# A change to a kernel

A Trainium2 kernel in raw Bass. Each change is traced through the code before it is run; then its result is given, and at the end why.

## The inputs

The reference program's inputs, by name, type and shape:

~~~text
L0_attn_x: float32 [16, 512, 256]
L0_attn_c_attn_w: float32 [768, 256]
L0_attn_c_attn_b: float32 [768]
L0_attn_q2l_w: float32 [32, 16]
L0_attn_q2l_b: float32 [32]
L0_attn_kv2l_w: float32 [32, 16]
L0_attn_kv2l_b: float32 [32]
L0_attn_l2o_w: float32 [16, 32]
L0_attn_l2o_b: float32 [16]
L0_attn_wqk_w: float32 [32, 32]
L0_attn_wqk_b: float32 [32]
L0_attn_cproj_w: float32 [256, 256]
L0_attn_cproj_b: float32 [256]
L0_ffn_wg: float32 [64, 256]
L0_ffn_shared_w1: float32 [1536, 256]
L0_ffn_shared_w2: float32 [256, 768]
L0_ffn_expert_w1: float32 [64, 1536, 256]
L0_ffn_expert_w2: float32 [64, 256, 768]
~~~

## The kernel

This version passes the check below. Parts that the changes do not touch are left out, as marked.

~~~python
from contextlib import ExitStack
import numpy as np
import concourse.bass as bass
from concourse import mybir
ALU = mybir.AluOpType
ACT = mybir.ActivationFunctionType
AX = mybir.AxisListType
F32 = mybir.dt.float32
BF16 = mybir.dt.bfloat16
I32 = mybir.dt.int32
P = 128
BATCH, SEQ, C = 16, 512, 256
TOK = BATCH * SEQ
CC = C // P
E, TOPK, CAP, F = 64, 8, 160, 768
FC = F // P
BLK = 512
# ... lines 18 to 21 left out
GRP = 4
NG = E // GRP
TAIL = CAP - P
NH, HD, L = 16, 16, 32
EPS = 1e-5
FLT_EPS = float(np.finfo(np.float32).eps)
def need(eng, sem, value):
    if isinstance(value, int) and value <= 0:
        return
    eng.wait_ge(sem, value)
class Steps:
    def __init__(self, eng, sem):
        self.eng, self.sem, self.base, self.n = eng, sem, 0, 0
    def step(self, instruction):
        instruction.then_inc(self.sem, 1)
        self.n += 1
    def settle(self):
        need(self.eng, self.sem, self.base + self.n)
    def settle_on(self, cell):
        self.settle()
# ... lines 42 to 48 left out
def rsqrt_refined(dve, st, out, var, std, tmp):
    for step in (lambda: dve.reciprocal(out[:], std[:]),
# ... lines 51 to 55 left out
        st.settle()
# ... lines 57 to 77 left out
def token_major(dram, i):
    return dram[bass.ds(i * BLK, BLK), :].rearrange("(t p) n -> p t n", p=P)
def ffn_dense(nc, tag, src, acc, xtab, cumtab, cend_dram, a):
    FR = mybir.dt.float32r
    with ExitStack() as ctx:
# ... lines 83 to 93 left out
        xin = [sb(f"xin{b}", [P, TPB, C]) for b in range(2)]
# ... lines 95 to 137 left out
        const_in = sem("const_in")
# ... lines 139 to 141 left out
        x_in = [sem(f"x_in{b}") for b in range(2)]
# ... lines 143 to 150 left out
        ln_ready = sem("ln_ready")
# ... lines 152 to 166 left out
        N_CONST = 3
        with nc.Block() as block:
            @block.sync
            def _(sp):
                def load_x(b):
                    need(sp, ln_ready, b.i - 1)
                    sp.dma_start(xin[b.odd][:], token_major(src, b.i)).then_inc(x_in[b.odd], 16)
                load_x(Blk(0, 0))
                sp.dma_start(ident[:], a["ident"]).then_inc(first_in, 16)
                sp.dma_start(w1, a["sw1"]).then_inc(first_in, 16)
                load_x(Blk(0, 1))
                for dst, s in ((wg_sb, a["wg"]), (tri_f, a["tri"]), (w2, a["sw2"])):
                    sp.dma_start(dst[:], s).then_inc(const_in, 16)
# ... lines 180 to 183 left out
                def keep_xln(b):
                    sp.wait_ge(ln_ready, b.i + 1)
                    sp.dma_start(token_major(xtab, b.i)[:, :, 0:C], xln[b.odd][:]).then_inc(tables_kept[b.odd], 16)
                def keep_route(b):
                    sp.wait_ge(route_ready, b.i + 1)
                    sp.dma_start(token_major(xtab, b.i)[:, :, C:ROW], gates_out[b.odd][:]).then_inc(tables_kept[b.odd], 16)
# ... lines 190 to 192 left out
                def keep_out(b):
                    sp.wait_ge(out_ready, 2 * b.i + 2)
                    sp.dma_start(token_major(acc, b.i), xout[b.odd][:]).then_inc(out_kept[b.odd], 16)
# ... lines 196 to 198 left out
                def turn(b, more):
                    need(sp, out_ready, 2 * (b.i - 1))
                    sp.dma_start(xres[b.odd][:], token_major(src, b.i)).then_inc(xres_in[b.odd], 16)
                    if more >= 2:
                        load_x(b.plus(2))
# ... lines 204 to 221 left out
            def _(pe):
                def turn_x(b):
                    pe.wait_ge(ln_ready, b.i + 1)
# ... lines 225 to 270 left out
                pe.wait_ge(const_in, 16 * N_CONST)
# ... lines 272 to 287 left out
            def _(act):
                def std_of(b):
                    act.wait_ge(var_ready, b.i + 1)
                    act.activation(std[:], varp[:], ACT.Sqrt).then_inc(std_ready, 1)
# ... lines 292 to 305 left out
                std_of(Blk(0, 0))
# ... lines 307 to 310 left out
                std_of(Blk(0, 1))
                exps(Blk(0, 0))
                def turn(b, more):
# ... lines 314 to 323 left out
                    if more >= 2:
                        std_of(b.plus(2))
                pairs_loop(nc, act, NBLK, turn)
            @block.vector
            def _(dve):
                st = Steps(dve, vec)
                st.step(dve.memset(carry[:], 0.0))
                def ln_stats(b):
                    dve.wait_ge(x_in[b.odd], 16 * (b.pair + 1))
                    for t in range(TPB):
                        st.step(dve.bn_stats(stats[:, t, :], xin[b.odd][:, t, :]))
                    st.settle_on(unused[:])
                    for t in range(TPB):
                        st.step(dve.bn_aggr(mv[:, t, :], stats[:, t, :]))
                    st.settle()
                    need(dve, std_ready, b.i)
                    dve.tensor_scalar(varp[:], mv[:, :, 1], EPS, None, ALU.add).then_inc(var_ready, 1)
                def ln_apply(b):
# ... lines 342 to 345 left out
                    for t in range(TPB):
                        last = dve.tensor_scalar(xln[b.odd][:, t, :], xin[b.odd][:, t, :], mv[:, t, 0:1],
# ... lines 348 to 350 left out
                    last.then_inc(ln_ready, 1)
# ... lines 352 to 357 left out
                def route_a(b):
# ... lines 359 to 361 left out
                    st.settle()
                    dve.tensor_tensor(zlog[:], lg, bc(negmax[:], E), ALU.add).then_inc(logits_read, 1)
                def route_b(b):
                    dve.wait_ge(ez_ready, b.i + 1)
                    st.step(dve.tensor_reduce(esum[:], ez[:], AX.X, ALU.add))
                    st.settle()
                    st.step(dve.reciprocal(rsum[:], esum[:]))
                    st.settle()
# ... lines 370 to 373 left out
                    st.settle()
                def route_c(b):
# ... lines 376 to 378 left out
                    st.settle()
# ... lines 380 to 382 left out
                    st.settle()
                    st.step(dve.reciprocal(trec[:], tclip[:]))
                    st.settle()
                    st.step(dve.tensor_scalar(thalf[:], trec[:], 0.5, None, ALU.mult))
                    st.settle()
                    st.step(dve.tensor_tensor(gscaled[:], gate[:], bc(thalf[:], E), ALU.mult))
                    st.settle()
                    dve.tensor_tensor(gates_out[b.odd][:], gscaled[:], mask[:], ALU.mult).then_inc(route_ready, 1)
                def cum_out(b):
                    dve.wait_ge(cum_ready, b.i + 1)
                    st.settle()
                    st.step(dve.tensor_scalar(cum_sb[b.odd][:], side[1][0:E, :], carry[:], None, ALU.add))
                    st.settle()
# ... lines 396 to 412 left out
                ln_stats(Blk(0, 0))
                ln_apply(Blk(0, 0))
                ln_stats(Blk(0, 1))
# ... lines 416 to 419 left out
                dve.wait_ge(const_in, 16 * N_CONST)
# ... lines 421 to 426 left out
                def turn(b, more):
# ... lines 428 to 441 left out
                    if more >= 2:
                        ln_stats(b.plus(2))
# ... lines 444 to 449 left out
def ffn_routed(nc, tag, acc, xtab, cumtab, cend_dram, a):
# ... lines 451 to 453 left out
    with ExitStack() as ctx:
# ... lines 455 to 495 left out
        const_in = sem("const_in")
# ... lines 497 to 500 left out
        held = sem("held")
# ... lines 502 to 518 left out
        N_CONST = 4 + GRP
# ... lines 520 to 531 left out
        with nc.Block() as block:
            @block.sync
            def _(sp):
                sp.dma_start(slot[:], a["slot"]).then_inc(const_in, 16)
                sp.dma_start(erow[:], a["erow"]).then_inc(const_in, 16)
                sp.dma_start(cend_all[:, 0:2 * GRP, :],
                             cend_dram[0:2 * GRP, :].unsqueeze(0).to_broadcast([P, 2 * GRP, NT])).then_inc(const_in, 16)
                for k in range(GRP):
                    rows = cend_dram.rearrange("(g k) t -> k g t", k=GRP)[k].unsqueeze(0)
                    sp.dma_start(cend_tail[TAIL * k:TAIL * (k + 1), :, :],
                                 rows.to_broadcast([TAIL, NG, NT])).then_inc(const_in, 16)
                sp.dma_start(ident[:], a["ident"]).then_inc(const_in, 16)
# ... lines 544 to 556 left out
            def _(pool):
                st = Steps(pool, held)
                def settle():
                    st.settle()
                    st.step(pool.tensor_tensor(unused[:, 0:1], unused[:, 1:2], unused[:, 2:3], ALU.add))
                pool.memset(unused[:], 0.0).then_inc(unused_set, 1)
                pool.wait_ge(unused_set, 1)
                def gather_cum(g):
                    pool.wait_ge(cum_idx_ready, g + 1)
                    need(pool, token_ready, g)
                    settle()
# ... lines 568 to 571 left out
                def gather_x(g):
# ... lines 573 to 575 left out
                    settle()
# ... lines 577 to 580 left out
                def add_y(g, k):
# ... lines 582 to 585 left out
                    settle()
# ... lines 587 to 602 left out
            def _(pe):
# ... lines 604 to 648 left out
                pe.wait_ge(const_in, 16 * N_CONST)
# ... lines 650 to 708 left out
            def _(dve):
                st = Steps(dve, vec)
                def tiles_of(g):
# ... lines 712 to 716 left out
                    st.settle()
                    st.step(dve.tensor_reduce(tile_of[:], ended[:], AX.X, ALU.add))
                    st.settle()
# ... lines 720 to 723 left out
                def tokens_of(g):
# ... lines 725 to 727 left out
                    st.settle()
                    st.step(dve.tensor_reduce(count[:], below[:], AX.X, ALU.add))
                    st.step(dve.tensor_scalar(pad[:], tile_of[:], float(NT), slot[:, CH:CH + 1], ALU.is_ge, ALU.mult))
                    st.settle()
                    st.step(dve.scalar_tensor_tensor(token0[:], tile_of[:], float(P), count[:], ALU.mult, ALU.add))
                    st.settle()
# ... lines 734 to 776 left out
                dve.wait_ge(const_in, 16 * N_CONST)
# ... lines 778 to 802 left out
STACK = 3 * L
SHIFT = STACK + 2
# ... lines 805 to 832 left out
def attention(nc, tag, src, dst, a):
    scale = float(np.float32(L ** -0.5))
    FR = mybir.dt.float32r
    with ExitStack() as ctx:
# ... lines 837 to 862 left out
        bvb = sb("bvb", [P, 2, P])
        kvbb = sb("kvbb", [L, P])
# ... lines 865 to 867 left out
        xin = sb("xin", [P, TPB, C])
# ... lines 869 to 878 left out
        stacks = sb("stacks", [SHIFT, NH - 4, 2, BLK], FR)
        stacks3 = [sb(f"stacks3_{b}", [SHIFT, 4, 2, BLK], FR) for b in range(2)]
# ... lines 881 to 904 left out
        const_in = sem("const_in")
        set_up = sem("set_up")
        set_mm = sem("set_mm")
        x_in = sem("x_in")
# ... lines 909 to 915 left out
        held = sem("held")
        rstd_ready = sem("rstd_ready")
        ln_ready = sem("ln_ready")
# ... lines 919 to 921 left out
        back_ready = sem("back_ready")
        back_act = sem("back_act")
        back_dve = sem("back_dve")
        split_ready = sem("split_ready")
        rotq_ready = sem("rotq_ready")
        rotk_ready = sem("rotk_ready")
        hi_ready = sem("hi_ready")
        smax_ready = sem("smax_ready")
        smax_read = sem("smax_read")
        neg_ready = sem("neg_ready")
        m_ready = sem("m_ready")
        score_ready = sem("score_ready")
        exp_ready = sem("exp_ready")
        pv_ready = sem("pv_ready")
        o_out = sem("o_out")
        xres_ready = sem("xres_ready")
        N_CONST = 17
        items = [x for slot in SLOTS for x in slot if x[0] != "max"]
        front = [x for x in items if x not in BACK]
        assert len(items) % 2 == 0 and [x for x in items if x in BACK] == BACK
        assert items[-2:] == front[-2:] and not any(name in BY_SCALAR for name, _ in items[-2:])
        NFA, NFD = read_before(front, len(front), True), read_before(front, len(front), False)
        NBA, NBD = read_before(BACK, len(BACK), True), read_before(BACK, len(BACK), False)
        def slot_items(k, with_front, with_back):
            return [x for x in SLOTS[k] if x[0] != "max" and (with_back if x in BACK else with_front)]
        def slot_heads(k):
            return [h for name, h in SLOTS[k] if name == "max"]
        def slot_order(k, with_front, with_back):
            here = slot_items(k, with_front, with_back)
            groups = [("max", (h, g)) for h in slot_heads(k) if with_front for g in range(len(GROUPS))]
            both = [x for pair in zip(here[1:], groups) for x in pair]
            return here[:1] + both + here[1 + len(groups):] + groups[max(len(here) - 1, 0):]
        def bank_of(item):
            return work[items.index(item) % 2]
        def before(item, with_front, with_back):
            at = items.index(item)
            earlier = [x for x in items[at % 2:at:2] if (with_back if x in BACK else with_front)]
            return earlier[-1] if earlier else None
        def wait_ready(eng, i, item):
            if item in BACK:
                eng.wait_ge(back_ready, len(BACK) * i + BACK.index(item) + 1)
            else:
                eng.wait_ge(front_ready, len(front) * i + front.index(item) + 1)
        def taken_by(item):
            scalar = item[0] in BY_SCALAR
            if item in BACK:
                return (back_act, NBA, read_before(BACK, BACK.index(item) + 1, True)) if scalar else \
                       (back_dve, NBD, read_before(BACK, BACK.index(item) + 1, False))
            return (front_act, NFA, read_before(front, front.index(item) + 1, True)) if scalar else \
                   (front_dve, NFD, read_before(front, front.index(item) + 1, False))
        def wait_taken(eng, i, item):
            s, per, place = taken_by(item)
            eng.wait_ge(s, per * i + place)
        max_order = [h for slot in SLOTS for name, h in slot if name == "max"]
        MAX_AT = {h: n for n, h in enumerate(max_order)}
        assert len(GROUPS) * NH % 2 == 0
        def group_tiles(g):
            return [(t, sum((x + 1) * P for x in GROUPS[g] if x < t)) for t in GROUPS[g]]
        def smax_bank(h, g):
            return smax[(len(GROUPS) * MAX_AT[h] + g) % 2]
        def stacked(b, h):
            return stacks[:, h, :, :] if h < NH - 4 else stacks3[b.odd][:, h - (NH - 4), :, :]
        def turns_of(c):
            at = CHUNKS.index(c)
            return at % 2, CHUNKS[at - 2]
# ... lines 987 to 992 stand in the diff
                                (cos, a["cos"]), (sin, a["sin"]), (kv8, a["kv8"]), (l2o8, a["l2o8"]),
                                (bmask, a["bmask"]), (wv, a["wv"]), (bv, a["bv"]), (kvb, a["kvb"]),
                                (wp, a["wp"])):
                    sp.dma_start(dst_[:], s).then_inc(const_in, 16)
                    n += 1
# ... lines 998 to 1006 stand in the diff
                    need(sp, score_ready, 3 * (NH * (b.i - (2 if c == 3 else 1)) + 4 * c + 4))
                    for h in range(4):
                        rows = slice(L * h, L * (h + 1))
                        for r, (k_part, q_part) in enumerate(((K_HI, Q_HI), (K_LO, Q_HI), (K_HI, Q_LO))):
                            sp.dma_start(stacked(b, 4 * c + h)[L * r:L * (r + 1), :, :].bitcast(F32),
                                         parts[own][rows, k_part:q_part + 1:q_part - k_part, :].bitcast(F32))\
                                .then_inc(stack_in[c], 16)
                def shift(b):
                    sp.wait_ge(m_ready, b.i + 1)
                    for r, part in ((STACK, m_hi), (STACK + 1, m_lo)):
                        sp.dma_start(stacks[r:r + 1, :, 1, :].bitcast(F32), part[0:NH - 4, :].bitcast(F32))\
                            .then_inc(shift_in, 16)
                        sp.dma_start(stacks3[b.odd][r:r + 1, :, 1, :].bitcast(F32), part[NH - 4:NH, :].bitcast(F32))\
                            .then_inc(shift_in, 16)
# ... lines 1021 to 1027 stand in the diff
                shift(Blk(0, 0))
                def turn(b, more):
                    i = b.i
                    if more >= 2:
                        load_x(i + 2)
                    if more:
                        stack(b.plus(1), CHUNKS[0])
                    if not isinstance(i, int) or i > 0:
                        keep_out(i - 1)
                    sp.dma_start(xres[:], token_major(src, i)).then_inc(xres_in, 16)
                    if more:
                        for c in CHUNKS[1:]:
                            stack(b.plus(1), c)
                        shift(b.plus(1))
                pairs_loop(nc, sp, BATCH, turn)
                keep_out(BATCH - 1)
                sp.wait_ge(out_kept, 16 * BATCH)
            @block.tensor
            def _(pe):
                def to_bank(i, item, with_front, with_back):
                    turn_i = i + 1 if item in BACK else i - 1
                    x = before(item, with_front, with_back)
                    if x:
                        wait_taken(pe, turn_i + (-1 if x in BACK else 1), x)
                    else:
                        need(pe, front_dve, NFD * (turn_i + 1) - 1 + items.index(item) % 2)
                    return bank_of(item)
                def front_item(i, item, with_back):
                    name, c = item
                    if name == "xT" and c == 0:
                        pe.wait_ge(ln_ready, i + 1)
                    if (name, c) == ("q", 0):
                        wait_taken(pe, i, ("xT", CC - 1))
                    if (name, c) == ("latq", CHUNKS[0]):
                        wait_taken(pe, i, ("q", CC - 1))
                    if (name, c) == ("latk", CHUNKS[0]):
                        wait_taken(pe, i, ("k", CC - 1))
                    if name == "qk":
                        pe.wait_ge(rotq_ready, HC * i + CHUNKS.index(c) + 1)
                    w = to_bank(i, item, True, with_back)
                    if name == "xT":
                        for t in range(TPB):
                            last = pe.transpose(w[:, t * P:(t + 1) * P], xln[:, t, c * P:(c + 1) * P], ident[:])
                    elif name in ("q", "k"):
                        o = (C if name == "k" else 0) + c * P
                        for h in range(CC):
                            last = pe.matmul(w[:], wqk_in[:, h, o:o + P], xT[:, h, :],
                                             start=(h == 0), stop=(h == CC - 1))
                    elif name == "v":
                        for t in range(2):
                            tok = (2 * c + t) * P
                            for h in range(CC):
                                last = pe.matmul(w[:, t * C:(t + 1) * C], xT[:, h, tok:tok + P], wvp[:, h, :],
                                                 start=(h == 0), stop=(h == CC - 1))
                    elif name == "qk":
                        last = pe.matmul(w[:], qk_w[:], rotq[:], start=True, stop=True)
                    else:
                        lw, x = (latq_w, qT) if "q" in name[3:4] else (latk_w, kT)
                        last = pe.matmul(w[:], lw[:, c % 2, int(name.endswith("_s")), :], x[:, c // 2, :],
                                         start=True, stop=True)
                    last.then_inc(front_ready, 1)
                def max_group(b, h, g):
                    if h % 4 == 0 and g == 0:
                        pe.wait_ge(stack_in[h // 4], 16 * 12 * (b.i + 1))
                    if h == 4 * CHUNKS[0] and g == 0:
                        need(pe, m_ready, b.i)
                    need(pe, smax_read, len(GROUPS) * (NH * b.i + MAX_AT[h]) + g - 1)
                    s, st_ = smax_bank(h, g), stacked(b, h)
                    for t, o in group_tiles(g):
                        pe.matmul(s[:, o:o + (t + 1) * P], st_[0:STACK, 1, t * P:(t + 1) * P],
                                  st_[0:STACK, 0, 0:(t + 1) * P], start=True, stop=False)
# ... lines 1099 to 1105 left out
                    last.then_inc(neg_ready, 1)
                def scores(b, h, kt):
                    x = NH * b.i + h
                    if h == 0 and kt == 0:
                        pe.wait_ge(shift_in, 64 * (b.i + 1))
                    st_ = stacked(b, h)
                    s, o = (score[kt], 0) if kt < 3 else (score[2], BLK - 2 * P)
                    if kt < 3:
                        need(pe, exp_ready, 3 * (x - 1) + kt + 1)
                    pe.matmul(s[:, o:o + BLK - kt * P], st_[:, 0, kt * P:(kt + 1) * P], st_[:, 1, kt * P:BLK],
                              start=True, stop=False)
                    last = pe.matmul(s[:, o:o + P], ident_b[:], masks[:, 1, :], start=False, stop=True)
                    if kt != 2:
                        last.then_inc(score_ready, 1)
                def weighted(i, h, kt):
                    x = NH * i + h
                    if kt < 3:
                        pe.wait_ge(exp_ready, 3 * x + kt + 1)
                    if kt == 0:
                        if h == 0:
                            wait_taken(pe, i, ("v", 1))
                            need(pe, o_out, HC * i)
                        elif h % 4 == 0:
                            pe.wait_ge(o_out, HC * i + h // 4)
                    q = L * (h % 4)
                    last = pe.matmul(obank[q:q + L, kt * P:BLK], v[:, kt, h, :],
                                     prob[h % 2][:, PO[kt]:PO[kt] + BLK - kt * P],
                                     start=(kt == 0), stop=(kt == TPB - 1))
                    if kt == TPB - 1:
                        last.then_inc(pv_ready, 1)
                def back_item(i, item, w):
                    name, c = item
                    if name == "o":
                        pe.wait_ge(o_out, HC * i + c + 1)
                        for t in range(TPB):
                            last = pe.transpose(w[:, t * P:(t + 1) * P], o_sb[:, c, t * P:(t + 1) * P], ident[:])
                    elif name == "yT":
                        if c == 0:
                            wait_taken(pe, i, ("o", HC - 1))
                        for t in range(TPB):
                            last = pe.transpose(w[:, t * P:(t + 1) * P], ytok[:, t, c * P:(c + 1) * P], ident[:])
                    else:
                        if c == 0:
                            wait_taken(pe, i, ("yT", CC - 1))
                        for t in range(2):
                            tok = (2 * c + t) * P
                            for h in range(CC):
                                last = pe.matmul(w[:, t * C:(t + 1) * C], yT[:, h, tok:tok + P], wp[:, h, :],
                                                 start=(h == 0), stop=(h == CC - 1))
                    last.then_inc(back_ready, 1)
                pe.wait_ge(const_in, 16 * (N_CONST + 1))
                pe.matmul(work[0][:, 0:P], kv8[:], l2o8[:], start=True, stop=True).then_inc(set_mm, 1)
                pe.wait_ge(set_up, 1)
                for h in range(CC):
                    for g in range(2):
                        pe.matmul(work[1][:, h * C + g * P:h * C + (g + 1) * P], wv[:, g, h * P:(h + 1) * P],
                                  at8[:], start=True, stop=True)
                for g in range(2):
                    pe.matmul(score[0][:, g * P:(g + 1) * P], bvb[:, g, :], at8[:], start=True, stop=False)
                    last = pe.matmul(score[0][:, g * P:(g + 1) * P], kvbb[:], l2o8[:], start=False, stop=True)
                last.then_inc(set_mm, 1)
                pe.wait_ge(set_up, 2)
                for k in range(len(SLOTS)):
                    for x in slot_order(k, True, False):
                        if x[0] == "max":
                            max_group(Blk(0, 0), *x[1])
# ... lines 1172 to 1177 stand in the diff
                    def banked(item):
                        if item in BACK:
                            back_item(i - 1, item, to_bank(i - 1, item, with_front, with_back))
                        else:
                            front_item(i + 1, item, with_back)
                    def to_take(x):
                        if x[0] == "max":
                            max_group(b.plus(1), *x[1])
                        else:
                            banked(x)
                    for item in slot_items(0, with_front, with_back):
                        banked(item)
                    for h in range(NH):
                        taken = slot_order(h + 1, with_front, with_back)
                        early = len(taken) // 2 if taken and all(x[0] == "max" for x in taken) and len(taken) > 3 else 0
                        for own, n in mixed(TPB, early):
                            if own:
                                scores(b, h, n)
                            else:
                                to_take(taken[n])
                        for own, n in mixed(TPB if h else 0, len(taken) - early):
                            if own:
                                weighted(i, h - 1, n)
                            else:
                                to_take(taken[n + early])
                    weighted(i, NH - 1, 0)
                    if more:
                        turn_maxima(i + 1)
                    for kt in range(1, TPB):
                        weighted(i, NH - 1, kt)
                    for item in slot_items(NH + 1, with_front, with_back):
                        banked(item)
                pairs_loop(nc, pe, BATCH, turn)
                wait_taken(pe, BATCH - 2, BACK[-1])
                for item in BACK:
                    if before(item, False, True):
                        wait_taken(pe, BATCH - 1, before(item, False, True))
                    back_item(BATCH - 1, item, bank_of(item))
            @block.scalar
            def _(act):
                def std_of(i):
                    act.wait_ge(var_ready, i + 1)
                    act.activation(std[:], varp[:], ACT.Sqrt).then_inc(std_ready, 1)
                def take(i, item):
                    name, c = item
                    if name == "qk":
                        own, before_ = turns_of(c)
                        need(act, stack_in[before_], 16 * 12 * (i + (CHUNKS.index(c) >= 2)))
                        act.wait_ge(rotk_ready, HC * i + CHUNKS.index(c) + 1)
                        act.activation(parts[own][:, K_HI, :], rotk[:], ACT.Copy).then_inc(hi_ready, 1)
                        wait_ready(act, i, item)
                        act.activation(parts[own][:, Q_HI, :], bank_of(item)[:], ACT.Identity, bias=cols[:, 8:9])\
                           .then_inc(hi_ready, 1)
                    if name not in BY_SCALAR:
                        return
                    wait_ready(act, i, item)
                    w = bank_of(item)
                    if name == "xT":
                        act.activation(xT[:, c, :], w[:], ACT.Copy).then_inc(front_act, 1)
                    elif name == "q":
                        act.activation(qT[:, c, :], w[:], ACT.Identity, bias=cols[:, c:c + 1]).then_inc(front_act, 1)
                    elif name == "k":
                        act.activation(kT[:, c, :], w[:], ACT.Identity, bias=cols[:, 2 + c:3 + c])\
                           .then_inc(front_act, 1)
                    else:
                        act.activation(yT[:, c, :], w[:], ACT.Copy).then_inc(back_act, 1)
                def exps(i, h):
                    x = NH * i + h
                    need(act, pv_ready, x - 1)
                    for j, width in ((0, BLK), (1, BLK - P), (2, BLK - P)):
                        act.wait_ge(score_ready, 3 * x + j + 1)
                        act.activation(prob[h % 2][:, PO[j]:PO[j] + width], score[j][:, 0:width], ACT.Exp,
                                       scale=scale).then_inc(exp_ready, 1)
                def o_take(i, c):
                    act.wait_ge(pv_ready, NH * i + 4 * c + 4)
# ... lines 1253 to 1263 stand in the diff
                        for item in slot_items(k, more > 0, not isinstance(i, int) or i > 0):
                            take(i - 1 if item in BACK else i + 1, item)
                    banked(0)
                    for h in range(NH):
                        if h % 4 == 1 and h > 4:
                            o_take(i, h // 4 - 1)
                        exps(i, h)
                        banked(h + 1)
                        if h == 3 and more >= 2:
                            std_of(i + 2)
                    o_take(i, HC - 1)
                    banked(NH + 1)
                pairs_loop(nc, act, BATCH, turn)
                for item in BACK:
                    take(BATCH - 1, item)
            @block.gpsimd
            def _(pool):
                st = Steps(pool, held)
                def ln_apply(i):
                    pool.wait_ge(rstd_ready, i + 1)
                    need(pool, front_act, (i - 1) * NFA + 2)
                    st.settle()
                    st.step(pool.tensor_tensor(cell[:, 0:1], cell[:, 1:2], cell[:, 2:3], ALU.add))
                    for t in range(TPB):
                        last = pool.tensor_scalar(xln[:, t, :], xin[:, t, :], mv[:, t, 0:1],
                                                  rstd[:, t:t + 1], ALU.subtract, ALU.mult)
                    last.then_inc(ln_ready, 1)
                def between(i, item):
                    name, c = item
                    n = CHUNKS.index(c) if name in ("latq_s", "latk_s", "qk") else None
                    if name == "latq_s":
                        wait_taken(pool, i, item)
                        if n:
                            wait_ready(pool, i, ("qk", CHUNKS[n - 1]))
                        else:
                            need(pool, front_ready, len(front) * (i - 1) + front.index(("qk", CHUNKS[-1])) + 1)
                        pool.tensor_tensor(rotq[:], rot["latq"][:], rot["latq_s"][:], ALU.add).then_inc(rotq_ready, 1)
                    elif name == "latk_s":
                        wait_taken(pool, i, item)
                        need(pool, split_ready, HC * i + n)
                        pool.tensor_tensor(rotk[:], rot["latk"][:], rot["latk_s"][:], ALU.add).then_inc(rotk_ready, 1)
                    elif name == "qk":
                        p_ = parts[turns_of(c)[0]]
                        wait_taken(pool, i, item)
                        pool.tensor_tensor(p_[:, K_LO, :], rotk[:], p_[:, K_HI, :].bitcast(F32), ALU.subtract)\
                            .then_inc(split_ready, 1)
                def turn(b, more):
                    for k in range(len(SLOTS)):
                        if more:
                            for item in slot_items(k, True, False):
                                between(b.i + 1, item)
                        if k == 5 and more >= 2:
                            ln_apply(b.i + 2)
                    pool.wait_ge(xres_in, 16 * (b.i + 1))
# ... lines 1318 to 1328 stand in the diff
                st = Steps(dve, vec)
                def ln_stats(i):
                    dve.wait_ge(x_in, 16 * (i + 1))
                    for t in range(TPB):
                        st.step(dve.bn_stats(stats[:, t, :], xin[:, t, :]))
                    need(dve, ln_ready, i)
                    st.settle_on(unused[:])
                    for t in range(TPB):
                        st.step(dve.bn_aggr(mv[:, t, :], stats[:, t, :]))
                    st.settle()
                    need(dve, std_ready, i)
                    dve.tensor_scalar(varp[:], mv[:, :, 1], EPS, None, ALU.add).then_inc(var_ready, 1)
                def ln_scale(i):
                    dve.wait_ge(std_ready, i + 1)
                    rsqrt_refined(dve, st, rstd, varp, std, newton)
                    dve.memset(unused[:], 0.0).then_inc(rstd_ready, 1)
                def take(i, item):
                    name, c = item
                    if name in BY_SCALAR:
                        return
                    wait_ready(dve, i, item)
                    w = bank_of(item)
                    if name == "v":
                        if c == 0:
                            need(dve, pv_ready, NH * i)
                        dve.tensor_tensor(v[:, 2 * c:2 * c + 2, :, 0:HD],
                                          w[:].rearrange("p (t h d) -> p t h d", t=2, h=NH),
                                          vbias[:].rearrange("p (h d) -> p h d", h=NH).unsqueeze(1)
                                          .to_broadcast([P, 2, NH, HD]), ALU.add).then_inc(front_dve, 1)
                    elif name == "o":
                        heads = w[:].rearrange("p (t h l) -> p t h l", t=TPB, h=4)
                        need(dve, back_dve, NBD * i + c)
                        st.step(dve.reciprocal(orec[:], heads[:, :, :, HD]))
                        st.settle()
                        dve.tensor_tensor(ytok[:, :, c * 64:(c + 1) * 64].rearrange("p t (h d) -> p t h d", h=4),
                                          heads[:, :, :, 0:HD], orec[:].unsqueeze(3).to_broadcast([P, TPB, 4, HD]),
                                          ALU.mult).then_inc(back_dve, 1)
                    elif name == "proj":
                        if c == 0:
                            dve.wait_ge(xres_ready, i + 1)
                            need(dve, out_kept, 16 * i)
                        dve.tensor_tensor(xout[:, 2 * c:2 * c + 2, :], w[:].rearrange("p (t n) -> p t n", t=2),
                                          xres[:, 2 * c:2 * c + 2, :], ALU.add).then_inc(back_dve, 1)
                    elif name == "qk":
                        p_ = parts[turns_of(c)[0]]
                        dve.wait_ge(hi_ready, 2 * (HC * i + CHUNKS.index(c)) + 2)
                        dve.scalar_tensor_tensor(p_[:, Q_LO, :], w[:], cols[:, 8:9], p_[:, Q_HI, :].bitcast(F32),
                                                 ALU.add, ALU.subtract).then_inc(front_dve, 1)
                    else:
                        is_q, swapped = name[3] == "q", name.endswith("_s")
                        bias = cols[:, (4 if is_q else 6) + swapped:(5 if is_q else 7) + swapped]
                        need(dve, rotq_ready if is_q else rotk_ready, HC * i + CHUNKS.index(c))
                        dve.scalar_tensor_tensor(rot[name][:], w[:], bias, sin[:] if swapped else cos[:],
                                                 ALU.add, ALU.mult).then_inc(front_dve, 1)
                def slot_takes(i_front, i_back, k, with_front, with_back):
                    for x in slot_order(k, with_front, with_back):
                        if x[0] == "max":
                            maxima(i_front, *x[1])
                        else:
                            take(i_back if x in BACK else i_front, x)
                def maxima(i, h, g):
                    dve.wait_ge(smax_ready, len(GROUPS) * (NH * i + MAX_AT[h]) + g + 1)
                    if MAX_AT[h] == 0 and g == 0:
                        need(dve, neg_ready, i)
                    for t, o in group_tiles(g):
                        last = dve.tensor_reduce(negmax[:, t, h:h + 1], smax_bank(h, g)[:, o:o + (t + 1) * P],
                                                 AX.X, ALU.max, negate=True)
                    last.then_inc(smax_read, 1)
                def split_maxima(i):
                    dve.wait_ge(neg_ready, i + 1)
                    need(dve, shift_in, 64 * i)
                    st.step(dve.tensor_copy(m_hi[:], smax[0][0:NH, :]))
# ... lines 1401 to 1416 stand in the diff
                st.step(dve.tensor_scalar(kvbb[:], kvbb[:], kvb[:], None, ALU.add))
                dve.wait_ge(set_mm, 1)
                st.settle()
                dve.tensor_tensor(at8[:], work[0][:, 0:P], bmask[:], ALU.mult).then_inc(set_up, 1)
                dve.wait_ge(set_mm, 2)
# ... lines 1422 to 1429 stand in the diff
                ln_scale(1)
                split_maxima(0)
                def turn(b, more):
                    i = b.i
                    for k in range(len(SLOTS)):
                        if k == len(SLOTS) - 1 and more:
                            split_maxima(i + 1)
                        slot_takes(i + 1, i - 1, k, more > 0, not isinstance(i, int) or i > 0)
                        if k == 3 and more >= 2:
                            ln_stats(i + 2)
                        if k == 5 and more >= 2:
                            ln_scale(i + 2)
                pairs_loop(nc, dve, BATCH, turn, st)
                for item in BACK:
                    take(BATCH - 1, item)
def program(nc, a):
    def scratch(name, shape):
        return nc.dram_tensor(name, shape, F32, kind="Internal").ap()
    xtab = scratch("xtab", [TOK + P, ROW])
    cumtab = scratch("cumtab", [(NT + 1) * E, P])
    cend = scratch("cend", [E, NT])
    x1 = scratch("x1", [TOK + P, C])
    x2 = scratch("x2", [TOK, C])
    ffn_dense(nc, "d1", a["x"], x1, xtab, cumtab, cend, a)
    ffn_routed(nc, "r1", x1, xtab, cumtab, cend, a)
    attention(nc, "at", x1, x2, a)
    ffn_dense(nc, "d2", x2, a["out"], xtab, cumtab, cend, a)
    ffn_routed(nc, "r2", a["out"], xtab, cumtab, cend, a)
def laid_out(v):
    f = {k: np.asarray(x) for k, x in v.items()}
    def image(w):
        return np.ascontiguousarray(w.T.reshape(-1, P, w.shape[0]).transpose(1, 0, 2))
    part = np.arange(P)
    pair = np.arange(L) ^ 1
    m = {"x": np.ascontiguousarray(f["L0_attn_x"].reshape(TOK, C)), "wg": image(f["L0_ffn_wg"]),
         "sw1": image(f["L0_ffn_shared_w1"]), "sw2": image(f["L0_ffn_shared_w2"])}
    w1, w2 = f["L0_ffn_expert_w1"], f["L0_ffn_expert_w2"]
    m["experts"] = np.concatenate(
        [w1.transpose(0, 2, 1).reshape(E, CC, P, 2 * F).transpose(0, 2, 1, 3).reshape(E, P, CC * 2 * F),
         w2.transpose(0, 2, 1).reshape(E, FC, P, C).transpose(0, 2, 1, 3).reshape(E, P, FC * C)], 2)
    m["ident"] = np.eye(P, dtype=np.float32)
    tri = np.zeros((P, TPB, BLK), np.float32)
    for t in range(TPB):
        tri[:, t, :] = np.arange(BLK)[None, :] >= t * P + part[:, None]
    m["tri"] = tri
    m["slot"] = np.stack([part] * GRP + [P + part % TAIL, part], 1).astype(np.float32)
    first = GRP * np.arange(NG)
    m["erow"] = np.stack([np.broadcast_to(first + k, (P, NG)) for k in range(GRP)]
                         + [first[None] + part[:, None] // TAIL], 2).astype(np.float32)
    wa, ba = f["L0_attn_c_attn_w"], f["L0_attn_c_attn_b"]
    m["wqkin"] = image(wa[0:2 * C])
    for name, w in (("latq", f["L0_attn_q2l_w"]), ("latk", f["L0_attn_kv2l_w"])):
        lat = np.zeros((P, 2, 2, P), np.float32)
        for half in range(2):
            for h in range(4):
                rows = slice(64 * half + HD * h, 64 * half + HD * (h + 1))
                lat[rows, half, 0, L * h:L * (h + 1)] = w.T
                lat[rows, half, 1, L * h:L * (h + 1)] = w[pair].T
        m[name] = lat
    qkw = np.zeros((P, P), np.float32)
    for h in range(4):
        qkw[L * h:L * (h + 1), L * h:L * (h + 1)] = f["L0_attn_wqk_w"].T
    m["qkw"] = qkw
    qb, kb = f["L0_attn_q2l_b"], f["L0_attn_kv2l_b"]
    m["cols"] = np.stack([ba[0:P], ba[P:C], ba[C:C + P], ba[C + P:2 * C], np.tile(qb, 4), np.tile(qb[pair], 4),
                          np.tile(kb, 4), np.tile(kb[pair], 4), np.tile(f["L0_attn_wqk_b"], 4)], 1)
# ... lines 1496 to 1502 left out
    m["bmask"] = (part[:, None] // HD == part[None] // HD).astype(np.float32)
# ... lines 1504 to 1522 left out
~~~

## The check

Each version is built for the chip and then run in the instruction-level simulator with its race detector on. The run must end, and the outputs must be finite and agree with the reference within bounds. A version can fail by a data race, a semaphore race, a deadlock, NaN or inf, wrong values, a read of memory that it has not written, or a refusal by the build. The simulator fills memory that was never written with NaN and refuses most reads of bytes that still belong to an earlier tile.

## Change 1, to the kernel above

~~~diff
--- before.py
+++ after.py
@@ -987,6 +987,10 @@
         with nc.Block() as block:
             @block.sync
             def _(sp):
+                def load_x(i):
+                    need(sp, ln_ready, i)
+                    sp.dma_start(xin[:], token_major(src, i)).then_inc(x_in, 16)
+                load_x(0)
                 n = 0
                 for dst_, s in ((ident, a["ident"]), (masks_f, a["masks"]), (wqk_in, a["wqkin"]),
                                 (latq_w, a["latq"]), (latk_w, a["latk"]), (qk_w, a["qkw"]), (cols, a["cols"]),
@@ -998,9 +1002,6 @@
                 sp.dma_start(l2ob[:], a["l2ob"].unsqueeze(0).to_broadcast([P, C])).then_inc(const_in, 16)
                 sp.dma_start(pbias[:], a["pbias"].unsqueeze(0).to_broadcast([P, C])).then_inc(const_in, 16)
                 assert n + 2 == N_CONST + 1
-                def load_x(i):
-                    need(sp, ln_ready, i)
-                    sp.dma_start(xin[:], token_major(src, i)).then_inc(x_in, 16)
                 def stack(b, c):
                     own, _ = turns_of(c)
                     sp.wait_ge(split_ready, HC * b.i + CHUNKS.index(c) + 1)
@@ -1021,7 +1022,6 @@
                 def keep_out(i):
                     sp.wait_ge(back_dve, NBD * (i + 1))
                     sp.dma_start(token_major(dst, i), xout[:]).then_inc(out_kept, 16)
-                load_x(0)
                 load_x(1)
                 for c in CHUNKS:
                     stack(Blk(0, 0), c)
@@ -1172,6 +1172,7 @@
                         else:
                             front_item(0, x, False)
                 turn_maxima(0)
+                pe.wait_ge(held, 5)
                 def turn(b, more):
                     i = b.i
                     with_front, with_back = more > 0, not isinstance(i, int) or i > 0
@@ -1253,11 +1254,12 @@
                     if c == 0:
                         need(act, back_ready, len(BACK) * (i - 1) + HC)
                     act.activation(o_sb[:, c, :], obank[:], ACT.Copy).then_inc(o_out, 1)
+                std_of(0)
                 act.wait_ge(const_in, 16 * (N_CONST + 1))
-                std_of(0)
-                std_of(1)
                 for item in front:
                     take(0, item)
+                    if item == ("k", CC - 1):
+                        std_of(1)
                 def turn(b, more):
                     i = b.i
                     def banked(k):
@@ -1318,11 +1320,17 @@
                     pool.tensor_tensor(xres[:], xres[:], pbias[:].unsqueeze(1).to_broadcast([P, TPB, C]), ALU.add)\
                         .then_inc(xres_ready, 1)
                 st.step(pool.memset(cell[:], 0.0))
-                pool.wait_ge(const_in, 16 * (N_CONST + 1))
+                st.step(pool.memset(v[:], 0.0))
+                for x in stacks3:
+                    st.settle()
+                    st.step(pool.memset(x[STACK:SHIFT, :, 0, :].bitcast(F32), 1.0))
+                st.settle()
+                st.step(pool.memset(v[:, :, :, HD:HD + 1], 1.0))
                 ln_apply(0)
                 for item in front:
                     between(0, item)
                 ln_apply(1)
+                pool.wait_ge(const_in, 16 * (N_CONST + 1))
                 pairs_loop(nc, pool, BATCH, turn, st)
             @block.vector
             def _(dve):
@@ -1401,16 +1409,14 @@
                     st.settle()
                     dve.tensor_tensor(m_lo[:], smax[0][0:NH, :], m_hi[:].bitcast(F32), ALU.subtract)\
                        .then_inc(m_ready, 1)
+                st.step(dve.memset(stacks[STACK:SHIFT, :, 0, :].bitcast(F32), 1.0))
+                st.step(dve.memset(bvb[:], 0.0))
+                st.step(dve.memset(kvbb[:], 0.0))
+                ln_stats(0)
+                ln_scale(0)
                 dve.wait_ge(const_in, 16 * (N_CONST + 1))
                 st.step(dve.tensor_copy(ident_b[:], ident[:]))
                 st.step(dve.tensor_copy(masks[:], masks_f[:]))
-                st.step(dve.memset(v[:], 0.0))
-                for x in [stacks] + stacks3:
-                    st.step(dve.memset(x[STACK:SHIFT, :, 0, :].bitcast(F32), 1.0))
-                st.settle()
-                st.step(dve.memset(v[:, :, :, HD:HD + 1], 1.0))
-                st.step(dve.memset(bvb[:], 0.0))
-                st.step(dve.memset(kvbb[:], 0.0))
                 st.settle()
                 for g in range(2):
                     st.step(dve.tensor_scalar(bvb[:, g, :], bvb[:, g, :], bv[:, g:g + 1], None, ALU.add))
@@ -1422,8 +1428,7 @@
                 st.step(dve.tensor_copy(wvp[:], work[1][:].rearrange("p (c n) -> p c n", c=CC)))
                 dve.tensor_tensor(vbias[:], score[0][:, 0:C], l2ob[:], ALU.add).then_inc(set_up, 1)
                 dve.wait_ge(set_up, 2)
-                ln_stats(0)
-                ln_scale(0)
+                dve.wait_ge(held, 5)
                 ln_stats(1)
                 for k in range(len(SLOTS)):
                     slot_takes(0, None, k, True, False)
~~~

### Trace

1. The hunks.
- Sync: `load_x` and `load_x(0)` move ahead of the constant DMAs (`xin`, `x_in`, `ln_ready`).
- PE: `pe.wait_ge(held, 5)` is added after `turn_maxima(0)`.
- ACT: `std_of(0)` goes above the `const_in` wait, and `std_of(1)` goes after `take(0, ("k", CC - 1))` (`std`, `varp`, `var_ready`, `std_ready`).
- Pool: it takes over the memsets of `v`, both `stacks3` and the ones column of `v` (`held`). The `const_in` wait goes below `ln_apply(1)`.
- DVE: the memsets of `stacks`, `bvb`, `kvbb` and `ln_stats(0)`, `ln_scale(0)` go above the `const_in` wait. `dve.wait_ge(held, 5)` is added after `set_up`.

2. Sync. `load_x(0)` calls `need(sp, ln_ready, 0)`, which emits nothing. The DMA raises `x_in` to 16, which `ln_stats(0)` waits for. `load_x(1)` waits `ln_ready >= 1`, so only one DMA is in flight on `x_in` at a time. `const_in` still has 18 DMAs, and every wait is for 16 × 18 = 288, the full count, matching `assert n + 2 == N_CONST + 1`. That `src` is complete from the previous block rests on the block boundary; those lines are not printed.

3. The count on `held`. The steps are `cell` (1), `v` zero (2), settle at 2, `stacks3[0]` (3), settle at 3, `stacks3[1]` (4), settle at 4, ones column (5). `ln_apply(0)` settles at 5 and adds step 6, and `ln_apply(1)` settles at 6 and adds step 7. Value 5 is reached by the fifth step alone: no later increment can come before it, because of the `st.settle()` in `ln_apply(0)`. The two writes to `v` overlap at column `HD`, and the settles at 2, 3 and 4 order them. The first pair, `cell` and `v`, touches disjoint tensors, and its settle waits for the full 2.

4. Can `held >= 5` be missed? `pairs_loop(nc, pool, BATCH, turn, st)` is not printed. `Steps.settle` waits on `self.base + self.n`, a cumulative count, and no printed line clears `held`. The five memsets wait only on each other, so the value arrives regardless of other engines. The increments up to 5 are unconditional, so neither new wait can close a cycle.

5. Readers of the Pool memsets. Rows 96 and 97 of `stacks3`, side 0 (`STACK` = 96, `SHIFT` = 98), are read by `scores` through `st_[:, 0, ...]` for heads 12 to 15, only inside `turn`, after `pe.wait_ge(held, 5)`. Before that wait, `max_group` reads `st_[0:STACK, ...]`, rows 0 to 95, which are disjoint; its lines 1099 to 1105 are left out. `stack` writes rows 0 to 95 and `shift` writes rows 96 and 97 on side 1, so neither meets the memset bytes. `v` is written by DVE in `take` for `"v"`, inside `slot_takes(0, ...)`, below `dve.wait_ge(held, 5)`. PE reads `v[:, kt, h, :]` in `weighted`, also below its wait. The memsets target SBUF only, start at partition 0 or 96, and use the float32 view for the `FR` tiles, so Pool may issue them.

6. DVE's early block. The three memsets touch different tensors. `ln_stats(0)` calls `st.settle_on`, which settles all three with the `bn_stats`. `bvb` and `kvbb` are then read by `tensor_scalar` after further settles. `stacks` rows 96 and 97 reach PE through `pe.wait_ge(set_up, 2)`, incremented by DVE after those settles. `ln_stats(0)` and `ln_scale(0)` name `xin`, `stats`, `mv`, `varp`, `std`, `rstd`, `newton`, `unused` and the immediate `EPS`, with no constant tile. The body of `rsqrt_refined` is partly left out, and its arguments hold no constant. `std_of(0)` reads only `varp` after `var_ready >= 1`, with no bias operand printed.

7. Does Pool read a constant before its moved wait? `ln_apply` reads `cell`, `xin`, `mv`, `rstd`. `between` reads `rot`, `rotk`, `parts`. The one constant is `pbias`, read in `turn`, below `pool.wait_ge(const_in, 288)`. `xin` reaches `ln_apply(0)` through `x_in`, then DVE, then `rstd_ready >= 1`.

8. First trip, for cycles. `x_in` 16, then `var_ready` 1, `std_ready` 1, `rstd_ready` 1, `ln_ready` 1 (the `front_act` need is negative at i = 0). That releases `load_x(1)`, giving `x_in` 32. DVE does its setup with PE (`set_mm` 1, `set_up` 1, `set_mm` 2, `set_up` 2) and passes `held`. `ln_stats(1)` needs `x_in` 32, `ln_ready` 1 and `std_ready` 1, all met, so `var_ready` reaches 2 before any `slot_takes`. `std_of(1)` therefore depends on no front item, and moving it later can only delay ACT's own increment. Does anything that ACT needs before `("k", 1)` wait on `std_ready` 2? In the prologue only `ln_scale(1)` does, and it follows all the `slot_takes(0, ...)`. ACT reaches `("k", 1)` through PE front work that, of the norm counts, needs only `ln_ready` 1. `SLOTS` is left out; `wait_taken(pe, i, ("k", CC - 1))` uses `front.index`, so the item is in `front`, and ACT's loop visits it once. `ln_apply(1)` waits `rstd_ready` 2 after all `between(0, ...)`, which need only block 0.

9. Hazards on the norm buffers with the new spacing.
- `mv`: `ln_stats(1)` overwrites it after `need(dve, ln_ready, 1)`, so Pool's read is done.
- `varp`: overwritten after `std_ready >= 1`, and DVE's own reads in `ln_scale(0)` end in `st.settle()`.
- `std`: `std_of(1)` writes after `var_ready` 2, which DVE raises after `ln_scale(0)` has settled.
- `rstd`: `ln_scale(1)` writes after the `ln_ready` wait in `ln_stats(1)`.
- `unused`: the memset ending `ln_scale(0)` increments `rstd_ready`, not `vec`. The next memset of `unused` follows `ln_ready >= 1`, which follows `rstd_ready` 1.
- ACT's neighbours of `std_of(1)` write `kT` and the next item's tile, which are disjoint from `std`.

10. Middle and last trips. At i = 7 `load_x(9)`, `std_of(9)`, `ln_stats(9)` and `ln_apply(9)` use `ln_ready` 9, `var_ready` 10, `x_in` 160 and `rstd_ready` 10. The prologue still contributes two increments to each of these, `x_in` counting 16 per DMA, so those values are reached as counted. At i = 15 `more` is 0 and no `load_x` is issued. `vec` loses four steps before its loop, which `st.n` tracks; no printed line of another engine waits on `vec`. No allocation changes.

11. Weighing. No printed line leaves an access unordered or a wait unmet. The riskiest new access is Pool's write of `v`, followed by DVE's write of `v[..., 0:HD]` and PE's reads of `v` and `stacks3`. `dve.wait_ge(held, 5)` and `pe.wait_ge(held, 5)` close it at the exact count of step 3. The remaining doubt lies in the unprinted `pairs_loop`, `settle_on` and `SLOTS`. The version is expected to pass.

Verdict before the run: it passes the check (chance of passing: 82 in 100).

### Result

The version passed the check.

## Why change 1 passed

A near version failed with a data race:

~~~text
RaceCondition: Serialization hazard (Pool instruction with Q7 core 6 writing SBUF partitions 96-111 then Pool instruction with Q7 core 0 writing SBUF partitions 96-111): the earlier instruction is Pool instruction #394 and engine Pool is only synchronized with Pool instructions through #392 when the current instruction issues; two Q7 cores both reading, or both writing, the same 16 SBUF partitions at the same time can corrupt data and hang the Pool engine (seen on trn2 hardware). Make the Pool engine wait for the earlier instruction's completion before it issues the current one.
Earlier instruction:
[cut]
~~~

From that version to this one:

~~~diff
--- before.py
+++ after.py
@@ -1323,4 +1323,5 @@
                 st.step(pool.memset(v[:], 0.0))
                 for x in stacks3:
+                    st.settle()
                     st.step(pool.memset(x[STACK:SHIFT, :, 0, :].bitcast(F32), 1.0))
                 st.settle()
~~~

The weakest place is the run of memsets that the change moves to Pool. `pool.memset(v[:], 0.0)` writes all 128 partitions from partition 0, so core 6 writes partitions 96-111; the allocation of `v` is not printed, but DVE fills `v[:, ...]` from an operand broadcast to `[P, 2, NH, HD]`. The next one, `x[STACK:SHIFT, :, 0, :]`, starts at partition 96 (`STACK` = 3 × 32). Cores count from the operand's start partition, so core 0 writes that same group.

The rule comes from the message: two Q7 cores writing the same 16 partitions at once can corrupt data and hang Pool, even in different tensors, so the later instruction must wait for the earlier to complete. The Trainium skill, GPSIMD Engine Reference, states the basis: consecutive Pool instructions are not a barrier between cores.

Without `st.settle()` in the loop, no wait stands between those memsets. The message names core 6 then core 0 on 96-111, the earlier being #394, with Pool synchronized only through #392; this matches `cell` as #393, the `v` memset as #394 and the first `stacks3` memset as the current instruction. With the line, Pool waits for `held` 2 before the first `stacks3` memset and 3 before the second. The existing settle at 4 separates them from the ones column. In the kernel before the change these memsets ran on DVE, where no Q7 cores are involved. Behaviour on a chip: not run.

The trace in hindsight. Step 3 decided it, with the right `held` counts (settles at 2, 3, 4; value 5 from the ones column), but not for the real reason. It valued the settles for ordering the two writes to `v`, which the settle at 4 alone does. Step 5 noted starts at "partition 0 or 96" and checked only legality; the core hazard on partitions 96-111 was never tested. Steps 2, 4, 5, 6 and 8 rested on left-out lines (block boundary, `pairs_loop`, `max_group`, `settle_on`, `rsqrt_refined`, `SLOTS`). The pass settles those doubts for the simulator only.

To carry over. When instructions are moved onto Pool, compare the start partitions of the Pool instructions' operands, even in different tensors. Where the starts differ and both write, or both read, the same 16 partitions, check that a wait on the earlier instruction's completion or an explicit drain stands between them.
